# Reordering the tables so a small one comes last, and rewriting the tail: merged last-table products, FM finish, and the non-binary-input check with its flag

A Trainium2 kernel in raw Bass, reviewed for correctness before it was run.

## The reference

~~~python
import numpy as np
import jax
import jax.numpy as jnp
def _softmax(x, axis=-1):
    return jax.nn.softmax(x, axis=axis)
def _gelu(x):
    return jax.nn.gelu(x, approximate=True)
def _silu(x):
    return jax.nn.silu(x)
def _sigmoid(x):
    return jax.nn.sigmoid(x)
def _layernorm(x, axis=-1, eps=1e-05):
    m = jnp.mean(x, axis=axis, keepdims=True)
    v = jnp.var(x, axis=axis, keepdims=True)
    return (x - m) / jnp.sqrt(v + eps)
def _scatter_add(tgt, idx, src, axis=0):
    return tgt.at[idx].add(src)
def _segment_sum(src, seg, n):
    return jax.ops.segment_sum(src, seg, n)
kernel_name = 'mk_rec_standalone_d1_rec_r8_ec5f32'
def setup_inputs(seed: int=0):
    np.random.seed(seed)
    _w = jnp.asarray
    def _rec_inputs():
        import jax
        import jax.numpy as jnp
        _rk = jax.random.key(seed)
        r_x0 = jax.random.bernoulli(jax.random.fold_in(_rk, 1), 1e-05, (1024, 12500)).astype(jnp.float32)
        r_x1 = jax.random.bernoulli(jax.random.fold_in(_rk, 2), 2e-05, (1024, 6250)).astype(jnp.float32)
        r_x2 = jax.random.bernoulli(jax.random.fold_in(_rk, 3), 5e-05, (1024, 2500)).astype(jnp.float32)
        r_x3 = jax.random.bernoulli(jax.random.fold_in(_rk, 4), 0.0001, (1024, 1250)).astype(jnp.float32)
        r_x4 = jax.random.bernoulli(jax.random.fold_in(_rk, 5), 0.0002, (1024, 625)).astype(jnp.float32)
        r_x5 = jax.random.bernoulli(jax.random.fold_in(_rk, 6), 0.0005, (1024, 250)).astype(jnp.float32)
        r_x6 = jax.random.bernoulli(jax.random.fold_in(_rk, 7), 0.001, (1024, 1000)).astype(jnp.float32)
        r_x7 = jax.random.bernoulli(jax.random.fold_in(_rk, 8), 0.002, (1024, 500)).astype(jnp.float32)
        r_x8 = jax.random.bernoulli(jax.random.fold_in(_rk, 9), 0.005, (1024, 200)).astype(jnp.float32)
        r_x9 = jax.random.bernoulli(jax.random.fold_in(_rk, 10), 0.01, (1024, 100)).astype(jnp.float32)
        return (r_x0, r_x1, r_x2, r_x3, r_x4, r_x5, r_x6, r_x7, r_x8, r_x9)
    r_x0, r_x1, r_x2, r_x3, r_x4, r_x5, r_x6, r_x7, r_x8, r_x9 = _rec_inputs()
    def _L0_rec_setup():
        import jax, jax.numpy as jnp
        import numpy as np
        VOCABS = [12500, 6250, 2500, 1250, 625, 250, 1000, 500, 200, 100]
        BATCH = 1024
        EMB_DIM = 64
        key = jax.random.key(seed)
        inp = {}
        for i, v in enumerate(VOCABS):
            key, k_idx, k_w = jax.random.split(key, 3)
            idx = jax.random.randint(k_idx, (BATCH,), 0, v)
            inp[f'x{i}'] = jax.nn.one_hot(idx, v, dtype=jnp.float32)
            inp[f'w{i}'] = jax.random.normal(k_w, (v, EMB_DIM), dtype=jnp.float32) * 0.05
        return inp
    _L0_rec_all = _L0_rec_setup()
    _L0_rec_in = {k: v for k, v in _L0_rec_all.items() if k in ('w0', 'w1', 'w2', 'w3', 'w4', 'w5', 'w6', 'w7', 'w8', 'w9')}
    del _L0_rec_all
    return {'r_x0': r_x0, 'r_x1': r_x1, 'r_x2': r_x2, 'r_x3': r_x3, 'r_x4': r_x4, 'r_x5': r_x5, 'r_x6': r_x6, 'r_x7': r_x7, 'r_x8': r_x8, 'r_x9': r_x9, 'L0_rec_w0': _L0_rec_in['w0'], 'L0_rec_w1': _L0_rec_in['w1'], 'L0_rec_w2': _L0_rec_in['w2'], 'L0_rec_w3': _L0_rec_in['w3'], 'L0_rec_w4': _L0_rec_in['w4'], 'L0_rec_w5': _L0_rec_in['w5'], 'L0_rec_w6': _L0_rec_in['w6'], 'L0_rec_w7': _L0_rec_in['w7'], 'L0_rec_w8': _L0_rec_in['w8'], 'L0_rec_w9': _L0_rec_in['w9']}
def reference(r_x0, r_x1, r_x2, r_x3, r_x4, r_x5, r_x6, r_x7, r_x8, r_x9, L0_rec_w0, L0_rec_w1, L0_rec_w2, L0_rec_w3, L0_rec_w4, L0_rec_w5, L0_rec_w6, L0_rec_w7, L0_rec_w8, L0_rec_w9):
    import jax
    import jax.numpy as jnp
    def _L0_rec_ref(x0, x1, x2, x3, x4, x5, x6, x7, x8, x9, w0, w1, w2, w3, w4, w5, w6, w7, w8, w9):
        import jax, jax.numpy as jnp
        import numpy as np
        VOCABS = [12500, 6250, 2500, 1250, 625, 250, 1000, 500, 200, 100]
        BATCH = 1024
        EMB_DIM = 64
        xs = [x0, x1, x2, x3, x4, x5, x6, x7, x8, x9]
        ws = [w0, w1, w2, w3, w4, w5, w6, w7, w8, w9]
        embs = [jnp.dot(x, w) for x, w in zip(xs, ws)]
        emb_sum = embs[0]
        q_emb = jnp.dot(xs[0] ** 2, ws[0] ** 2)
        for i in range(1, len(xs)):
            emb_sum = emb_sum + embs[i]
            q_emb = q_emb + jnp.dot(xs[i] ** 2, ws[i] ** 2)
        fm_ans = 0.5 * (emb_sum ** 2 - q_emb)
        return jnp.concatenate([fm_ans] + embs, axis=-1)
    y = _L0_rec_ref(r_x0, r_x1, r_x2, r_x3, r_x4, r_x5, r_x6, r_x7, r_x8, r_x9, L0_rec_w0, L0_rec_w1, L0_rec_w2, L0_rec_w3, L0_rec_w4, L0_rec_w5, L0_rec_w6, L0_rec_w7, L0_rec_w8, L0_rec_w9)
    return y
_drawn_inputs = setup_inputs
def setup_inputs(seed=0):
    import zlib
    import numpy as np
    out = dict(_drawn_inputs(seed))
    spreads = {}
    factors = {}
    for name, (base, spread) in spreads.items():
        noise = np.random.default_rng([zlib.crc32(name.encode()), seed]).standard_normal(out[name].shape)
        drawn = base * np.exp(spread * noise) if base else spread * noise
        out[name] = jnp.asarray(drawn.astype(out[name].dtype))
    for name, factor in factors.items():
        out[name] = (out[name] * factor).astype(out[name].dtype)
    return out
~~~

## The kernel before

This version passed the check below.

~~~python
from contextlib import ExitStack
import concourse.bass as bass
from concourse import mybir
ALU = mybir.AluOpType
ACT = mybir.ActivationFunctionType
F32 = mybir.dt.float32
BF16 = mybir.dt.bfloat16
I32 = mybir.dt.int32
P = 128
D = 64
BATCH = 1024
NB = BATCH // P
PARTS = 6
PD = PARTS * D
VOCABS = [12500, 6250, 2500, 1250, 625, 250, 1000, 500, 200, 100]
NT = len(VOCABS)
TILES = [-(-v // P) for v in VOCABS]
FULL = [2, 2, 2, 2]
ORDER = [
    (8, [[1, 1]]),
    (6, [FULL]),
    (7, [[2, 2]]),
    (4, [[2, 2, 1]]),
    (0, [FULL] * 11 + [[2, 2, 1]] * 2),
    (9, [[1]]),
    (5, [[2]]),
    (1, [FULL] * 5 + [[2, 2], [2, 2, 1]]),
    (3, [[2, 2, 2], [2, 2]]),
    (2, [FULL, [2, 2, 2], [2, 2, 1, 1]]),
]
STEPS = [
    ("load", 8), ("load", 6), ("load", 7), ("load", 4), ("load", 0),
    ("head", 8), ("head", 6), ("stage", 8), ("head", 7), ("stage", 6), ("head", 4), ("stage", 7),
    ("head", 0), ("stage", 4), ("load", 9), ("load", 5), ("load", 1),
    ("rest", 0), ("load", 3), ("load", 2), ("head", 9), ("head", 5), ("head", 1), ("stage", 0), ("stage", 9), ("stage", 5),
    ("rest", 1), ("head", 3), ("stage", 1), ("rest", 3), ("head", 2), ("stage", 3), ("rest", 2),
]
IN_ROOM_OF_0 = (2, 3)
SLOTS = 2 * len(FULL)
CHUNK = max(FULL)
GROUP = sum(FULL)
NGROUPS = sum(len(groups) for _, groups in ORDER)
NCHUNKS = sum(len(g) for _, groups in ORDER for g in groups)
class Group:
    def __init__(self, table, chunk, tile, sizes):
        self.table, self.chunk, self.tile, self.sizes = table, chunk, tile, sizes
        self.tiles = sum(sizes)
        self.last = False
        self.split = self.buffer = self.free_after = None
class Table:
    def __init__(self, table, sizes, chunk):
        self.table, self.groups, tile = table, [], 0
        for s in sizes:
            self.groups.append(Group(table, chunk, tile, s))
            chunk, tile = chunk + len(s), tile + sum(s)
        assert tile == TILES[table]
        self.groups[-1].last = True
        self.end = chunk
        pairs = (sizes.count(FULL) - 1) // 2
        self.pairs = pairs if pairs > 1 else 0
        assert all(s == FULL for s in sizes[:1 + 2 * self.pairs]) or not self.pairs
        self.looped = self.groups[1:3] if self.pairs else []
        self.straight = self.groups[1 + 2 * self.pairs:]
def plan():
    tables, chunk = {}, 0
    for t, sizes in ORDER:
        tables[t] = Table(t, sizes, chunk)
        chunk = tables[t].end
    split, shared = 0, []
    for step, t in STEPS:
        if step not in ("head", "rest"):
            continue
        for group in tables[t].groups[:1] if step == "head" else tables[t].groups[1:]:
            group.split, split = split, split + 1
            if len(tables[t].groups) == 1:
                group.buffer = f"parts_of_{t}"
                continue
            group.buffer = f"parts{len(shared) % 2}"
            if group in tables[t].looped:
                group.free_after = group.chunk - len(group.sizes)
            elif len(shared) >= 2:
                group.free_after = shared[-2].chunk + len(shared[-2].sizes)
            shared.append(group)
    return tables
def rec_kernel(nc, xs, ws, out):
    tables = plan()
    w_first = {}
    total = 0
    for t, _ in ORDER:
        if t not in IN_ROOM_OF_0:
            w_first[t] = total
            total += TILES[t]
    at = w_first[0]
    for t in IN_ROOM_OF_0:
        w_first[t] = at
        at += TILES[t]
    assert at <= w_first[0] + TILES[0]
    x_dram = [x.rearrange("(p t) b -> p (t b)", p=P) for x in xs]
    w_dram = [w.rearrange("(p t) d -> p (t d)", p=P) for w in ws]
    with ExitStack() as ctx:
        def sb(name, shape, dt):
            return ctx.enter_context(nc.sbuf_tensor(name, shape, dt))
        def sem(name):
            return ctx.enter_context(nc.semaphore(name))
        sums = ctx.enter_context(nc.psum_tensor("sums", [P, NB, 512], F32))
        w_all = sb("w_all", [P, total * D], F32)
        x_ring = [sb(f"x_ring{s}", [P, CHUNK * BATCH], F32) for s in range(SLOTS)]
        parts = {f"parts{i}": sb(f"parts{i}", [P, GROUP, PD], BF16) for i in range(2)}
        for t, table in tables.items():
            if len(table.groups) == 1:
                name = table.groups[0].buffer
                parts[name] = sb(name, [P, TILES[t], PD], BF16)
        w_now = sb("w_now", [P, GROUP, D], F32)
        w_rest = sb("w_rest", [P, GROUP, D], F32)
        w_square = sb("w_square", [P, GROUP, D], F32)
        q_rest = sb("q_rest", [P, GROUP, D], F32)
        differs = [sb(f"differs{i}", [P, CHUNK * BATCH], mybir.dt.uint8) for i in range(2)]
        odd_counts = sb("odd_counts", [P, NCHUNKS], F32)
        odd_total = sb("odd_total", [P, 1], F32)
        odd_flag = sb("odd_flag", [1, 1], I32)
        ones = sb("ones", [P, 1], F32)
        zeros = sb("zeros", [P, P], BF16)
        stages = [sb(f"stage{i}", [P, NB, PD], F32) for i in range(2)]
        low_sum = sb("low_sum", [P, NB, D], F32)
        emb_sum = sb("emb_sum", [P, NB, D], F32)
        q_low = sb("q_low", [P, NB, D], F32)[:, :, :]
        q_total = sb("q_total", [P, NB, D], F32)
        q_last = sb("q_last", [P, NB, D], F32)
        out_sb = sb("out_sb", [P, NT + 1, NB, D], F32)
        w_landed = [sem(f"w_landed{t}") for t in range(NT)]
        x_landed = [sem(f"x_landed{s}") for s in range(SLOTS)]
        x_multiplied = sem("x_multiplied")
        x_checked = sem("x_checked")
        w_copied = sem("w_copied")
        w_high = sem("w_high")
        w_middle = sem("w_middle")
        w_rested = sem("w_rested")
        squared = sem("squared")
        q_high = sem("q_high")
        q_middle = sem("q_middle")
        q_rested = sem("q_rested")
        w_low = sem("w_low")
        parts_ready = sem("parts_ready")
        constants = sem("constants")
        bank_summed = sem("bank_summed")
        even_copied = sem("even_copied")
        odd_copied = sem("odd_copied")
        combined = sem("combined")
        fm_ready = sem("fm_ready")
        last_emb = sem("last_emb")
        last_q_copied = sem("last_q_copied")
        last_q_summed = sem("last_q_summed")
        q_chain = sem("q_chain")
        emb_added = sem("emb_added")
        q_added = sem("q_added")
        odd_ready = sem("odd_ready")
        odd_summed = sem("odd_summed")
        flag_ready = sem("flag_ready")
        stored = sem("stored")
        gx_landed = sem("gx_landed")
        gw_landed = sem("gw_landed")
        gx_ready = sem("gx_ready")
        g_multiplied = sem("g_multiplied")
        g_added = sem("g_added")
        g_chain = sem("g_chain")
        g_done = sem("g_done")
        block = ctx.enter_context(nc.Block())
        last_stage = stages[(NT - 1) % 2]
        lower, upper = slice(0, NB // 2), slice(NB // 2, NB)
        def run_head(eng, table, step):
            group = table.groups[0]
            step(group, 0, group.chunk, group.split)
        def run_rest(eng, table, step):
            if table.pairs:
                with eng.Fori(0, table.pairs) as i:
                    for group in table.looped:
                        step(group, i, group.chunk + SLOTS * i, group.split + 2 * i)
            for group in table.straight:
                step(group, 0, group.chunk, group.split)
        def wait_whole(eng, n, b):
            if b < NB - 1:
                eng.wait_ge(bank_summed, (NB - 1) * n + b + 1)
            else:
                eng.wait_ge(x_multiplied, tables[ORDER[n][0]].end)
        def w_tiles(group, i):
            at = (w_first[group.table] + group.tile + 2 * group.tiles * i) * D
            return w_all[:, bass.ds(at, group.tiles * D)].rearrange("p (t d) -> p t d", d=D)
        @block.sync
        def _(sp):
            def load(group, i, k, g):
                at = group.tile + 2 * group.tiles * i
                for c, n in enumerate(group.sizes):
                    slot = (group.chunk + c) % SLOTS
                    if group.chunk + c >= SLOTS:
                        sp.wait_ge(x_multiplied, k + (c + 1 - SLOTS))
                        sp.wait_ge(x_checked, k + (c + 1 - SLOTS))
                    sp.dma_start(x_ring[slot][:, 0:n * BATCH],
                                 x_dram[group.table][:, bass.ds(at * BATCH, n * BATCH)]
                                 ).then_inc(x_landed[slot], 16)
                    at = at + n
            for t, _ in ORDER:
                run_head(sp, tables[t], load)
                run_rest(sp, tables[t], load)
            sp.wait_ge(last_emb, 2)
            sp.dma_start(out[ORDER[-1][0] + 1], out_sb[:, ORDER[-1][0] + 1, :, :]).then_inc(stored, 16)
            sp.wait_ge(fm_ready, 1)
            sp.dma_start(out[0], out_sb[:, 0, :, :]).then_inc(stored, 16)
            sp.wait_ge(flag_ready, 1)
            odd = sp.value_load(odd_flag[0:1, 0:1], min_val=0, max_val=P * NCHUNKS * CHUNK * BATCH)
            sp.wait_ge(stored, 16 * (NT + 1))
            with sp.If(odd != 0):
                for t in range(NT):
                    base = sum(TILES[:t])
                    with sp.Fori(0, TILES[t]) as i:
                        sp.wait_ge(g_multiplied, base + i + 1)
                        sp.dma_start(x_ring[0][:, 0:BATCH],
                                     x_dram[t][:, bass.ds(i * BATCH, BATCH)]).then_inc(gx_landed, 16)
                        sp.dma_start(w_rest[:, 0, :], w_dram[t][:, bass.ds(i * D, D)]
                                     ).then_inc(gw_landed, 16)
                sp.wait_ge(g_done, 1)
                for t in range(NT + 1):
                    sp.dma_start(out[t], out_sb[:, t, :, :]).then_inc(stored, 16)
                sp.wait_ge(stored, 2 * 16 * (NT + 1))
        @block.scalar
        def _(act):
            def load(t):
                if t in IN_ROOM_OF_0:
                    act.wait_ge(w_copied, tables[0].groups[-1].split + 1)
                act.dma_start(w_all[:, w_first[t] * D:(w_first[t] + TILES[t]) * D],
                              w_dram[t]).then_inc(w_landed[t], 16)
            def split(group, i, k, g):
                part = parts[group.buffer][:, 0:group.tiles, :]
                if group.free_after is not None:
                    act.wait_ge(x_multiplied, k - (group.chunk - group.free_after))
                act.wait_ge(w_copied, g + 1)
                nc.scalar.activation(part[:, :, 0:D], w_now[:, 0:group.tiles, :], ACT.Copy).then_inc(w_high, 1)
                act.wait_ge(squared, g + 1)
                nc.scalar.activation(part[:, :, 3 * D:4 * D], w_square[:, 0:group.tiles, :],
                                     ACT.Copy).then_inc(q_high, 1)
                act.wait_ge(w_rested, g + 1)
                nc.scalar.activation(part[:, :, D:2 * D], w_rest[:, 0:group.tiles, :],
                                     ACT.Copy).then_inc(w_middle, 1)
                act.wait_ge(q_rested, g + 1)
                nc.scalar.activation(part[:, :, 4 * D:5 * D], q_rest[:, 0:group.tiles, :],
                                     ACT.Copy).then_inc(q_middle, 1)
            def store(n):
                t = ORDER[n][0]
                act.dma_start(out[t + 1], out_sb[:, t + 1, :, :]).then_inc(stored, 16)
            def to_stage(n):
                stage = stages[n % 2]
                if n >= 2:
                    act.wait_ge(emb_added, n - 1)
                    act.wait_ge(q_added, n - 1)
                    store(n - 2)
                for b in range(0, NB, 2):
                    wait_whole(act, n, b)
                    nc.scalar.activation(stage[:, b, :], sums[:, b, 0:PD], ACT.Copy
                                         ).then_inc(even_copied, 1)
            for step, t in STEPS:
                if step == "load":
                    load(t)
                elif step == "head":
                    run_head(act, tables[t], split)
                elif step == "rest":
                    run_rest(act, tables[t], split)
                else:
                    to_stage([u for u, _ in ORDER].index(t))
            for n in range(NT - 3, NT - 1):
                act.wait_ge(emb_added, n + 1)
                store(n)
            for step, banks in enumerate((upper, lower)):
                if step:
                    act.wait_ge(last_emb, 1)
                else:
                    wait_whole(act, NT - 1, NB - 1)
                nc.scalar.activation(last_stage[:, banks, 3 * D:], sums[:, banks, 3 * D:PD],
                                     ACT.Copy).then_inc(last_q_copied, 1)
            act.wait_ge(odd_summed, 1)
            nc.scalar.activation(odd_flag[0:1, 0:1], sums[0:1, NB - 1, PD:PD + 1], ACT.Copy
                                 ).then_inc(flag_ready, 1)
        @block.gpsimd
        def _(pool):
            def split(group, i, k, g):
                part = parts[group.buffer][:, 0:group.tiles, :]
                w = w_now[:, 0:group.tiles, :]
                rest, square = w_rest[:, 0:group.tiles, :], w_square[:, 0:group.tiles, :]
                qrest = q_rest[:, 0:group.tiles, :]
                if group.split:
                    pool.wait_ge(parts_ready, g)
                pool.wait_ge(w_landed[group.table], 16)
                nc.gpsimd.tensor_copy(w, w_tiles(group, i)).then_inc(w_copied, 1)
                pool.wait_ge(w_copied, g + 1)
                nc.gpsimd.tensor_tensor(square, w, w, ALU.mult).then_inc(squared, 1)
                pool.wait_ge(w_high, g + 1)
                nc.gpsimd.tensor_tensor(rest, w, part[:, :, 0:D], ALU.subtract).then_inc(w_rested, 1)
                pool.wait_ge(q_high, g + 1)
                nc.gpsimd.tensor_tensor(qrest, square, part[:, :, 3 * D:4 * D], ALU.subtract
                                        ).then_inc(q_rested, 1)
                pool.wait_ge(w_middle, g + 1)
                nc.gpsimd.tensor_tensor(part[:, :, 2 * D:3 * D], rest, part[:, :, D:2 * D],
                                        ALU.subtract).then_inc(w_low, 1)
                pool.wait_ge(q_middle, g + 1)
                nc.gpsimd.tensor_tensor(part[:, :, 5 * D:6 * D], qrest, part[:, :, 4 * D:5 * D],
                                        ALU.subtract).then_inc(parts_ready, 1)
            def combine_q(n):
                stage = stages[n % 2]
                pool.wait_ge(even_copied, NB // 2 * (n + 1))
                pool.wait_ge(odd_copied, NB // 2 * (n + 1))
                nc.gpsimd.tensor_tensor(q_low, stage[:, :, 4 * D:5 * D], stage[:, :, 5 * D:], ALU.add
                                        ).then_inc(q_chain, 1)
                pool.wait_ge(q_chain, 2 * n + 1)
                nc.gpsimd.tensor_tensor(q_last[:, :, :], q_low, stage[:, :, 3 * D:4 * D], ALU.add
                                        ).then_inc(q_chain, 1)
                pool.wait_ge(q_chain, 2 * n + 2)
                if n == 0:
                    pool.wait_ge(constants, 4)
                nc.gpsimd.tensor_tensor(q_total[:, :, :], q_total[:, :, :], q_last[:, :, :], ALU.add
                                        ).then_inc(q_added, 1)
                pool.wait_ge(q_added, n + 1)
            for step, t in STEPS:
                if step == "head":
                    run_head(pool, tables[t], split)
                elif step == "rest":
                    run_rest(pool, tables[t], split)
                elif step == "stage":
                    combine_q([u for u, _ in ORDER].index(t))
            for step, banks in enumerate((upper, lower)):
                q, part = q_last[:, banks, :], last_stage[:, banks, :]
                pool.wait_ge(last_q_copied, step + 1)
                nc.gpsimd.tensor_tensor(q, part[:, :, 4 * D:5 * D], part[:, :, 5 * D:], ALU.add
                                        ).then_inc(q_chain, 1)
                pool.wait_ge(q_chain, 2 * (NT - 1) + step + 1)
                nc.gpsimd.tensor_tensor(q, q, part[:, :, 3 * D:4 * D], ALU.add
                                        ).then_inc(last_q_summed, 1)
        @block.tensor
        def _(pe):
            def multiply(group, i, k, g):
                part = parts[group.buffer]
                pe.wait_ge(w_low, g + 1)
                pe.wait_ge(parts_ready, g + 1)
                tile = 0
                for c, n in enumerate(group.sizes):
                    slot = (group.chunk + c) % SLOTS
                    pe.wait_ge(x_landed[slot], 16 * ((group.chunk + c) // SLOTS + 1 + i))
                    x = x_ring[slot][:, :].bitcast(BF16).rearrange("p (t b h) -> p t b h", h=2, b=BATCH)
                    for t in range(n):
                        tile += 1
                        whole = group.last and tile == group.tiles
                        for b in range(NB):
                            last = nc.tensor.matmul(sums[:, b, 0:PD], x[:, t, b * P:(b + 1) * P, 1],
                                                    part[:, tile - 1, :], start=False, stop=False,
                                                    skip_group_check=True)
                            if whole and b < NB - 1:
                                last.then_inc(bank_summed, 1)
                    last.then_inc(x_multiplied, 1)
            pe.wait_ge(constants, 1)
            for n, (t, _) in enumerate(ORDER):
                for b in range(NB):
                    if n:
                        pe.wait_ge(odd_copied if b % 2 else even_copied,
                                   NB // 2 * (n - 1) + b // 2 + 1)
                    nc.tensor.matmul(sums[:, b, PD:PD + 1], zeros[:, :], zeros[:, 0:1],
                                     start=True, stop=True, skip_group_check=True)
                run_head(pe, tables[t], multiply)
                run_rest(pe, tables[t], multiply)
            pe.wait_ge(constants, 2)
            pe.wait_ge(last_q_copied, 1)
            pe.wait_ge(last_emb, 2)
            pe.wait_ge(odd_ready, 1)
            nc.tensor.matmul(sums[0:1, NB - 1, PD:PD + 1], odd_total[:, :], ones[:, :], start=True,
                             stop=True, skip_group_check=True).then_inc(odd_summed, 1)
            pe.wait_ge(flag_ready, 1)
            odd = pe.value_load(odd_flag[0:1, 0:1], min_val=0, max_val=P * NCHUNKS * CHUNK * BATCH)
            with pe.If(odd != 0):
                w_tile, wq_tile = w_rest[:, 0, :], w_square[:, 0, :]
                for t in range(NT):
                    base = sum(TILES[:t])
                    with pe.Fori(0, TILES[t]) as i:
                        pe.wait_ge(gx_landed, 16 * (base + i + 1))
                        pe.wait_ge(gw_landed, 16 * (base + i + 1))
                        pe.wait_ge(gx_ready, 2 * (base + i + 1))
                        for b in range(NB):
                            nc.tensor.matmul(sums[:, b, 0:D], x_ring[0][:, b * P:(b + 1) * P],
                                             w_tile, start=True, stop=True, skip_group_check=True)
                            last = nc.tensor.matmul(sums[:, b, D:2 * D], x_ring[1][:, b * P:(b + 1) * P],
                                                    wq_tile, start=False, stop=True,
                                                    skip_group_check=True)
                        last.then_inc(g_multiplied, 1)
        @block.vector
        def _(dve):
            nc.vector.memset(zeros[:, :], 0.0).then_inc(constants, 1)
            nc.vector.memset(ones[:, :], 1.0).then_inc(constants, 1)
            nc.vector.memset(emb_sum[:, :, :], 0.0).then_inc(constants, 1)
            nc.vector.memset(q_total[:, :, :], 0.0).then_inc(constants, 1)
            def check(group, i, k, g):
                for c, n in enumerate(group.sizes):
                    slot = (group.chunk + c) % SLOTS
                    dve.wait_ge(x_landed[slot], 16 * ((group.chunk + c) // SLOTS + 1 + i))
                    if group.chunk + c >= 2:
                        dve.wait_ge(x_checked, k + c - 1)
                    x = x_ring[slot][:, 0:n * BATCH]
                    nc.vector.scalar_tensor_tensor(out=differs[(group.chunk + c) % 2][:, 0:n * BATCH], in0=x, scalar=0.0,
                                                   in1=x, op0=ALU.is_gt, op1=ALU.not_equal,
                                                   accum_out=odd_counts[:, bass.ds(k + c, 1)]
                                                   ).then_inc(x_checked, 1)
            chain = [0]
            def link(ins, done):
                ins.then_inc(done, 1)
                chain[0] += 1
                dve.wait_ge(done, chain[0])
            def to_stage(n):
                if n >= 2:
                    dve.wait_ge(q_added, n - 1)
                for b in range(1, NB, 2):
                    wait_whole(dve, n, b)
                    nc.vector.tensor_copy(stages[n % 2][:, b, :], sums[:, b, 0:PD]
                                          ).then_inc(odd_copied, 1)
            def combine(n):
                t = ORDER[n][0]
                emb, stage = out_sb[:, t + 1, :, :], stages[n % 2]
                if n == 0:
                    dve.wait_ge(constants, 4)
                dve.wait_ge(even_copied, NB // 2 * (n + 1))
                dve.wait_ge(odd_copied, NB // 2 * (n + 1))
                link(nc.vector.tensor_tensor(low_sum[:, :, :], stage[:, :, D:2 * D],
                                             stage[:, :, 2 * D:3 * D], ALU.add), combined)
                link(nc.vector.tensor_tensor(emb, low_sum[:, :, :], stage[:, :, 0:D], ALU.add),
                     combined)
                nc.vector.tensor_tensor(emb_sum[:, :, :], emb_sum[:, :, :], emb, ALU.add
                                        ).then_inc(emb_added, 1)
                dve.wait_ge(emb_added, n + 1)
            waiting = []
            for n, (t, _) in enumerate(ORDER):
                run_head(dve, tables[t], check)
                run_rest(dve, tables[t], check)
                if n < NT - 1:
                    to_stage(n)
                    waiting.append(n)
                    if TILES[ORDER[n + 1][0]] > 2 or len(waiting) == 2:
                        while waiting:
                            combine(waiting.pop(0))
            dve.wait_ge(x_checked, NCHUNKS)
            nc.vector.tensor_reduce(odd_total[:, :], odd_counts[:, :], mybir.AxisListType.X,
                                    ALU.add).then_inc(odd_ready, 1)
            emb = out_sb[:, ORDER[-1][0] + 1, :, :]
            def over_parts(banks):
                nc.vector.tensor_reduce(
                    emb[:, banks, :], sums[:, banks, 0:3 * D].rearrange("p b (k d) -> p b d k", k=3),
                    mybir.AxisListType.X, ALU.add).then_inc(last_emb, 1)
            wait_whole(dve, NT - 1, NB // 2 - 1)
            over_parts(lower)
            dve.wait_ge(last_q_copied, 1)
            over_parts(upper)
            dve.wait_ge(last_emb, 2)
            fm = out_sb[:, 0, :, :]
            link(nc.vector.tensor_tensor(emb_sum[:, :, :], emb_sum[:, :, :], emb, ALU.add), combined)
            link(nc.vector.scalar_tensor_tensor(out=fm, in0=emb_sum[:, :, :], scalar=0.5,
                                                in1=emb_sum[:, :, :], op0=ALU.mult, op1=ALU.mult),
                 combined)
            dve.wait_ge(last_q_summed, 2)
            link(nc.vector.tensor_tensor(q_total[:, :, :], q_total[:, :, :], q_last[:, :, :],
                                         ALU.add), combined)
            nc.vector.scalar_tensor_tensor(out=fm, in0=q_total[:, :, :], scalar=-0.5, in1=fm,
                                           op0=ALU.mult, op1=ALU.add).then_inc(fm_ready, 1)
            dve.wait_ge(flag_ready, 1)
            odd = dve.value_load(odd_flag[0:1, 0:1], min_val=0, max_val=P * NCHUNKS * CHUNK * BATCH)
            with dve.If(odd != 0):
                steps = [0]
                def g_link(ins):
                    ins.then_inc(g_chain, 1)
                    steps[0] += 1
                    dve.wait_ge(g_chain, steps[0])
                q = q_total[:, :, :]
                dve.wait_ge(stored, 16 * (NT + 1))
                dve.wait_ge(x_multiplied, NCHUNKS)
                dve.wait_ge(parts_ready, NGROUPS)
                nc.vector.nop().then_inc(g_multiplied, 1)
                g_link(nc.vector.memset(q, 0.0))
                g_link(nc.vector.memset(emb_sum[:, :, :], 0.0))
                for t in range(NT):
                    base = sum(TILES[:t])
                    emb = out_sb[:, t + 1, :, :]
                    g_link(nc.vector.memset(emb, 0.0))
                    with dve.Fori(0, TILES[t]) as i:
                        dve.wait_ge(gx_landed, 16 * (base + i + 1))
                        dve.wait_ge(gw_landed, 16 * (base + i + 1))
                        w = w_rest[:, 0, :]
                        nc.vector.tensor_tensor(x_ring[1][:, 0:BATCH], x_ring[0][:, 0:BATCH],
                                                x_ring[0][:, 0:BATCH], ALU.mult).then_inc(gx_ready, 1)
                        nc.vector.tensor_tensor(w_square[:, 0, :], w, w, ALU.mult).then_inc(gx_ready, 1)
                        dve.wait_ge(g_multiplied, base + i + 2)
                        nc.vector.tensor_tensor(emb, emb, sums[:, :, 0:D], ALU.add)
                        nc.vector.tensor_tensor(q, q, sums[:, :, D:2 * D], ALU.add).then_inc(g_added, 1)
                        dve.wait_ge(g_added, base + i + 1)
                    g_link(nc.vector.tensor_tensor(emb_sum[:, :, :], emb_sum[:, :, :], emb, ALU.add))
                g_link(nc.vector.tensor_tensor(fm, emb_sum[:, :, :], emb_sum[:, :, :], ALU.mult))
                g_link(nc.vector.tensor_tensor(fm, fm, q, ALU.subtract))
                nc.vector.tensor_scalar(fm, fm, 0.5, None, ALU.mult).then_inc(g_done, 1)
def kernel(**inputs):
    import numpy as _np
    import concourse.bacc as _bacc
    from concourse.bass_utils import run_bass_kernel_spmd as _run
    nc = _bacc.Bacc("TRN2", target_bir_lowering=False, num_devices=1)
    arrays, xs, ws = {}, [], []
    for i, tiles in enumerate(TILES):
        x, w = _np.asarray(inputs[f"r_x{i}"]), _np.asarray(inputs[f"L0_rec_w{i}"])
        pad = ((0, tiles * P - VOCABS[i]), (0, 0))
        for name, a, aps in ((f"in_x{i}_dram", x.T, xs), (f"in_w{i}_dram", w, ws)):
            a = _np.ascontiguousarray(_np.pad(a, pad))
            arrays[name] = a
            aps.append(nc.dram_tensor(name, a.shape, F32, kind="ExternalInput").ap())
    out = nc.dram_tensor("out_0_dram", (NT + 1, P, NB, D), F32, kind="ExternalOutput").ap()
    rec_kernel(nc, xs, ws, out)
    r = _run(nc, [arrays], core_ids=[0])
    got = r.results[0]["out_0_dram"]
    return _np.ascontiguousarray(got.transpose(2, 1, 0, 3).reshape(BATCH, (NT + 1) * D))
~~~

## The change

The change shortens the work left after the last input chunk lands. A four-tile table (7) now goes last, and its three bf16 parts are accumulated by the TensorEngine into one 128-column area (embedding and squared sum), so no staging or recombination is needed. VectorE adds that area straight from PSUM into `emb_sum` and `q_total`, ScalarE copies the embedding out, and the FM result is finished at once. The checks of the last two x chunks and the odd-value total move behind the FM result, off the critical path.

~~~diff
--- before.py
+++ after.py
@@ -18,25 +18,29 @@
 FULL = [2, 2, 2, 2]
 ORDER = [
     (8, [[1, 1]]),
     (6, [FULL]),
-    (7, [[2, 2]]),
     (4, [[2, 2, 1]]),
     (0, [FULL] * 11 + [[2, 2, 1]] * 2),
     (9, [[1]]),
     (5, [[2]]),
     (1, [FULL] * 5 + [[2, 2], [2, 2, 1]]),
     (3, [[2, 2, 2], [2, 2]]),
-    (2, [FULL, [2, 2, 2], [2, 2, 1, 1]]),
+    (2, [FULL, [2, 2, 2], [2, 2, 2]]),
+    (7, [[2, 1, 1]]),
 ]
 STEPS = [
-    ("load", 8), ("load", 6), ("load", 7), ("load", 4), ("load", 0),
-    ("head", 8), ("head", 6), ("stage", 8), ("head", 7), ("stage", 6), ("head", 4), ("stage", 7),
-    ("head", 0), ("stage", 4), ("load", 9), ("load", 5), ("load", 1),
-    ("rest", 0), ("load", 3), ("load", 2), ("head", 9), ("head", 5), ("head", 1), ("stage", 0), ("stage", 9), ("stage", 5),
+    ("load", 8), ("load", 6), ("load", 4), ("load", 0),
+    ("head", 8), ("head", 6), ("stage", 8), ("head", 4), ("stage", 6), ("head", 0), ("stage", 4),
+    ("load", 9), ("load", 5), ("load", 1), ("rest", 0), ("load", 3), ("load", 2), ("load", 7),
+    ("head", 9), ("head", 5), ("head", 1), ("stage", 0), ("stage", 9), ("stage", 5),
     ("rest", 1), ("head", 3), ("stage", 1), ("rest", 3), ("head", 2), ("stage", 3), ("rest", 2),
+    ("head", 7), ("stage", 2),
 ]
 IN_ROOM_OF_0 = (2, 3)
+LAST = ORDER[-1][0]
+assert TILES[LAST] <= 4
+UNCHECKED = 2
 SLOTS = 2 * len(FULL)
 CHUNK = max(FULL)
 GROUP = sum(FULL)
 NGROUPS = sum(len(groups) for _, groups in ORDER)
@@ -147,10 +151,9 @@
         odd_copied = sem("odd_copied")
         combined = sem("combined")
         fm_ready = sem("fm_ready")
         last_emb = sem("last_emb")
-        last_q_copied = sem("last_q_copied")
-        last_q_summed = sem("last_q_summed")
+        half_read = sem("half_read")
         q_chain = sem("q_chain")
         emb_added = sem("emb_added")
         q_added = sem("q_added")
         odd_ready = sem("odd_ready")
@@ -164,9 +167,8 @@
         g_added = sem("g_added")
         g_chain = sem("g_chain")
         g_done = sem("g_done")
         block = ctx.enter_context(nc.Block())
-        last_stage = stages[(NT - 1) % 2]
         lower, upper = slice(0, NB // 2), slice(NB // 2, NB)
         def run_head(eng, table, step):
             group = table.groups[0]
             step(group, 0, group.chunk, group.split)
@@ -200,10 +202,8 @@
                     at = at + n
             for t, _ in ORDER:
                 run_head(sp, tables[t], load)
                 run_rest(sp, tables[t], load)
-            sp.wait_ge(last_emb, 2)
-            sp.dma_start(out[ORDER[-1][0] + 1], out_sb[:, ORDER[-1][0] + 1, :, :]).then_inc(stored, 16)
             sp.wait_ge(fm_ready, 1)
             sp.dma_start(out[0], out_sb[:, 0, :, :]).then_inc(stored, 16)
             sp.wait_ge(flag_ready, 1)
             odd = sp.value_load(odd_flag[0:1, 0:1], min_val=0, max_val=P * NCHUNKS * CHUNK * BATCH)
@@ -267,17 +267,16 @@
                     to_stage([u for u, _ in ORDER].index(t))
             for n in range(NT - 3, NT - 1):
                 act.wait_ge(emb_added, n + 1)
                 store(n)
-            for step, banks in enumerate((upper, lower)):
-                if step:
-                    act.wait_ge(last_emb, 1)
-                else:
-                    wait_whole(act, NT - 1, NB - 1)
-                nc.scalar.activation(last_stage[:, banks, 3 * D:], sums[:, banks, 3 * D:PD],
-                                     ACT.Copy).then_inc(last_q_copied, 1)
+            for step, banks in enumerate((lower, upper)):
+                act.wait_ge(half_read, step + 1)
+                nc.scalar.activation(out_sb[:, LAST + 1, banks, :], sums[:, banks, PD:PD + D], ACT.Copy
+                                     ).then_inc(last_emb, 1)
+            act.wait_ge(last_emb, 2)
+            store(NT - 1)
             act.wait_ge(odd_summed, 1)
-            nc.scalar.activation(odd_flag[0:1, 0:1], sums[0:1, NB - 1, PD:PD + 1], ACT.Copy
+            nc.scalar.activation(odd_flag[0:1, 0:1], sums[0:1, NB - 1, 0:1], ACT.Copy
                                  ).then_inc(flag_ready, 1)
         @block.gpsimd
         def _(pool):
             def split(group, i, k, g):
@@ -323,18 +322,20 @@
                 elif step == "rest":
                     run_rest(pool, tables[t], split)
                 elif step == "stage":
                     combine_q([u for u, _ in ORDER].index(t))
-            for step, banks in enumerate((upper, lower)):
-                q, part = q_last[:, banks, :], last_stage[:, banks, :]
-                pool.wait_ge(last_q_copied, step + 1)
-                nc.gpsimd.tensor_tensor(q, part[:, :, 4 * D:5 * D], part[:, :, 5 * D:], ALU.add
-                                        ).then_inc(q_chain, 1)
-                pool.wait_ge(q_chain, 2 * (NT - 1) + step + 1)
-                nc.gpsimd.tensor_tensor(q, q, part[:, :, 3 * D:4 * D], ALU.add
-                                        ).then_inc(last_q_summed, 1)
         @block.tensor
         def _(pe):
+            def products(bank, x, w, merged):
+                if not merged:
+                    return nc.tensor.matmul(sums[:, bank, 0:PD], x, w, start=False, stop=False,
+                                            skip_group_check=True)
+                for part in (2, 1, 0):
+                    last = nc.tensor.matmul(
+                        sums[:, bank, PD:PD + 2 * D].rearrange("p (m d) -> p m d", m=2), x,
+                        w.rearrange("p (m k d) -> p k m d", m=2, k=3)[:, part], start=False,
+                        stop=False, skip_group_check=True)
+                return last
             def multiply(group, i, k, g):
                 part = parts[group.buffer]
                 pe.wait_ge(w_low, g + 1)
                 pe.wait_ge(parts_ready, g + 1)
@@ -346,11 +347,10 @@
                     for t in range(n):
                         tile += 1
                         whole = group.last and tile == group.tiles
                         for b in range(NB):
-                            last = nc.tensor.matmul(sums[:, b, 0:PD], x[:, t, b * P:(b + 1) * P, 1],
-                                                    part[:, tile - 1, :], start=False, stop=False,
-                                                    skip_group_check=True)
+                            last = products(b, x[:, t, b * P:(b + 1) * P, 1], part[:, tile - 1, :],
+                                            merged=group.table == LAST)
                             if whole and b < NB - 1:
                                 last.then_inc(bank_summed, 1)
                     last.then_inc(x_multiplied, 1)
             pe.wait_ge(constants, 1)
@@ -363,12 +363,10 @@
                                      start=True, stop=True, skip_group_check=True)
                 run_head(pe, tables[t], multiply)
                 run_rest(pe, tables[t], multiply)
             pe.wait_ge(constants, 2)
-            pe.wait_ge(last_q_copied, 1)
             pe.wait_ge(last_emb, 2)
-            pe.wait_ge(odd_ready, 1)
-            nc.tensor.matmul(sums[0:1, NB - 1, PD:PD + 1], odd_total[:, :], ones[:, :], start=True,
+            nc.tensor.matmul(sums[0:1, NB - 1, 0:1], odd_total[:, :], ones[:, :], start=True,
                              stop=True, skip_group_check=True).then_inc(odd_summed, 1)
             pe.wait_ge(flag_ready, 1)
             odd = pe.value_load(odd_flag[0:1, 0:1], min_val=0, max_val=P * NCHUNKS * CHUNK * BATCH)
             with pe.If(odd != 0):
@@ -391,24 +389,28 @@
             nc.vector.memset(zeros[:, :], 0.0).then_inc(constants, 1)
             nc.vector.memset(ones[:, :], 1.0).then_inc(constants, 1)
             nc.vector.memset(emb_sum[:, :, :], 0.0).then_inc(constants, 1)
             nc.vector.memset(q_total[:, :, :], 0.0).then_inc(constants, 1)
+            def check_chunk(group, i, k, c):
+                n, slot = group.sizes[c], (group.chunk + c) % SLOTS
+                dve.wait_ge(x_landed[slot], 16 * ((group.chunk + c) // SLOTS + 1 + i))
+                if group.chunk + c >= 2:
+                    dve.wait_ge(x_checked, k + c - 1)
+                x = x_ring[slot][:, 0:n * BATCH]
+                nc.vector.scalar_tensor_tensor(out=differs[(group.chunk + c) % 2][:, 0:n * BATCH],
+                                               in0=x, scalar=0.0, in1=x, op0=ALU.is_gt,
+                                               op1=ALU.not_equal,
+                                               accum_out=odd_counts[:, bass.ds(k + c, 1)]
+                                               ).then_inc(x_checked, 1)
             def check(group, i, k, g):
-                for c, n in enumerate(group.sizes):
-                    slot = (group.chunk + c) % SLOTS
-                    dve.wait_ge(x_landed[slot], 16 * ((group.chunk + c) // SLOTS + 1 + i))
-                    if group.chunk + c >= 2:
-                        dve.wait_ge(x_checked, k + c - 1)
-                    x = x_ring[slot][:, 0:n * BATCH]
-                    nc.vector.scalar_tensor_tensor(out=differs[(group.chunk + c) % 2][:, 0:n * BATCH], in0=x, scalar=0.0,
-                                                   in1=x, op0=ALU.is_gt, op1=ALU.not_equal,
-                                                   accum_out=odd_counts[:, bass.ds(k + c, 1)]
-                                                   ).then_inc(x_checked, 1)
-            chain = [0]
+                for c in range(len(group.sizes)):
+                    if group.chunk + c < NCHUNKS - UNCHECKED:
+                        check_chunk(group, i, k, c)
+            links = {}
             def link(ins, done):
                 ins.then_inc(done, 1)
-                chain[0] += 1
-                dve.wait_ge(done, chain[0])
+                links[done] = links.get(done, 0) + 1
+                dve.wait_ge(done, links[done])
             def to_stage(n):
                 if n >= 2:
                     dve.wait_ge(q_added, n - 1)
                 for b in range(1, NB, 2):
@@ -438,31 +440,27 @@
                     waiting.append(n)
                     if TILES[ORDER[n + 1][0]] > 2 or len(waiting) == 2:
                         while waiting:
                             combine(waiting.pop(0))
+            dve.wait_ge(q_added, NT - 1)
+            for banks in (lower, upper):
+                wait_whole(dve, NT - 1, banks.stop - 1)
+                nc.vector.tensor_tensor(emb_sum[:, banks, :], sums[:, banks, PD:PD + D],
+                                        emb_sum[:, banks, :], ALU.add)
+                link(nc.vector.tensor_tensor(q_total[:, banks, :], sums[:, banks, PD + D:PD + 2 * D],
+                                             q_total[:, banks, :], ALU.add), half_read)
+            fm = out_sb[:, 0, :, :]
+            link(nc.vector.scalar_tensor_tensor(out=fm, in0=emb_sum[:, :, :], scalar=0.5,
+                                                in1=emb_sum[:, :, :], op0=ALU.mult, op1=ALU.mult),
+                 combined)
+            nc.vector.scalar_tensor_tensor(out=fm, in0=q_total[:, :, :], scalar=-0.5, in1=fm,
+                                           op0=ALU.mult, op1=ALU.add).then_inc(fm_ready, 1)
+            final = tables[LAST].groups[-1]
+            for c in range(len(final.sizes) - UNCHECKED, len(final.sizes)):
+                check_chunk(final, 0, final.chunk, c)
             dve.wait_ge(x_checked, NCHUNKS)
             nc.vector.tensor_reduce(odd_total[:, :], odd_counts[:, :], mybir.AxisListType.X,
                                     ALU.add).then_inc(odd_ready, 1)
-            emb = out_sb[:, ORDER[-1][0] + 1, :, :]
-            def over_parts(banks):
-                nc.vector.tensor_reduce(
-                    emb[:, banks, :], sums[:, banks, 0:3 * D].rearrange("p b (k d) -> p b d k", k=3),
-                    mybir.AxisListType.X, ALU.add).then_inc(last_emb, 1)
-            wait_whole(dve, NT - 1, NB // 2 - 1)
-            over_parts(lower)
-            dve.wait_ge(last_q_copied, 1)
-            over_parts(upper)
-            dve.wait_ge(last_emb, 2)
-            fm = out_sb[:, 0, :, :]
-            link(nc.vector.tensor_tensor(emb_sum[:, :, :], emb_sum[:, :, :], emb, ALU.add), combined)
-            link(nc.vector.scalar_tensor_tensor(out=fm, in0=emb_sum[:, :, :], scalar=0.5,
-                                                in1=emb_sum[:, :, :], op0=ALU.mult, op1=ALU.mult),
-                 combined)
-            dve.wait_ge(last_q_summed, 2)
-            link(nc.vector.tensor_tensor(q_total[:, :, :], q_total[:, :, :], q_last[:, :, :],
-                                         ALU.add), combined)
-            nc.vector.scalar_tensor_tensor(out=fm, in0=q_total[:, :, :], scalar=-0.5, in1=fm,
-                                           op0=ALU.mult, op1=ALU.add).then_inc(fm_ready, 1)
             dve.wait_ge(flag_ready, 1)
             odd = dve.value_load(odd_flag[0:1, 0:1], min_val=0, max_val=P * NCHUNKS * CHUNK * BATCH)
             with dve.If(odd != 0):
                 steps = [0]
~~~

## The check

The check is the build for the chip, then a run in the instruction-level simulator with its race detector on. The run must end, and the outputs must be finite and agree with the reference within bounds. The ways it can end:

A. it passes
B. a data race: two accesses to the same memory (SBUF, PSUM or DRAM) that nothing orders, a PSUM bank conflict among them
C. a semaphore race: a wait that different increments can meet, or an increment or clear that is not ordered with a wait and can change what the wait sees
D. deadlock or hang: instructions wait on each other for ever, whether the build finds the cycle, the simulator stops, or the run times out
E. NaN or inf turns up in an output or on the way
F. wrong values: finite, but they differ from the reference by more than the check allows
G. a read of memory that was never written or still holds another tile's data, or an access out of bounds
H. the build refuses the kernel: no space, an operand or instruction that the hardware rules do not allow, or a check of the builder such as low-precision accumulation
I. the chip stops the program with an error

## The review, before the run

**Least trusted place: the odd-value matmul on TensorE.** It reads `odd_total[:, :]` as its stationary operand. The only writer is VectorE's `tensor_reduce(odd_total[:, :], odd_counts[:, :], ...).then_inc(odd_ready, 1)`.

- The old code had `pe.wait_ge(odd_ready, 1)` before the matmul. The new code deletes it, and no engine waits on `odd_ready` any more.
- The remaining waits are `pe.wait_ge(constants, 2)` and `pe.wait_ge(last_emb, 2)`.
- `last_emb` comes from ScalarE after `act.wait_ge(half_read, step + 1)`. `half_read` is raised by the two `q_total` additions.
- After the second `half_read`, VectorE still runs two 512-element FM instructions, two 1024-element `check_chunk` calls and then the reduce. None of these is behind `last_emb`.
- No path therefore leads from the reduce to the matmul, or from the matmul back to the reduce. The write and the read of `odd_total` are unordered.

By timing the read comes first. ScalarE copies 256 elements per partition, under half a microsecond, and then TensorE goes. VectorE needs several microseconds. `odd_total` has never been written then, so the matmul reads bytes that nothing has written. The root fault is an unordered read and write. A per-instruction NaN check or an uninitialised-read check could report it first.

**Chunk counts.** 2+4+3+50+1+1+25+5+10+3 = 104 = `NCHUNKS`. Tile sums match: table 2 is 8+6+6 = 20, table 7 is 2+1+1 = 4. The last table holds chunks 101 to 103. Chunk 101 is checked in the loop, 102 and 103 at the end.

**Deferred checks.** Slots 6 and 7 get no later load. Their waits are 16·13, which matches 13 loads each. `x_checked` reaches 104. SP's largest wait on it is 96, so the deferral blocks no load.

**PSUM area.** `PD + 2 * D` = 512 columns, exactly one bank. The `start=True` zero matmul writes column 384 and clears the other written bits of that bank, as the Trainium skill's PSUM page describes. Part 2 then adds onto zero in column 384 and overwrites the rest; parts 1 and 0 accumulate. `(m k d)` with m=2, k=3 matches the layout w high/middle/low, then q high/middle/low. Adding small parts first is numerically fine.

**Banks.** VectorE reads banks 0–3 after `bank_summed` ≥ 67 and banks 4–7 after `x_multiplied` ≥ 104. ScalarE reads a half only after VectorE has finished it, so the engines use different banks. The flag matmul on bank 7 follows `last_emb` 2, behind all reads of that bank.

**Accumulators.** `dve.wait_ge(q_added, NT - 1)` needs 9, and `combine_q` runs for n = 0..8. `emb_sum` was waited through `emb_added`. The unsignalled `emb_sum` additions precede the signalled `q_total` additions on the same in-order engine.

**`link`.** Counting per semaphore is needed now: `combined` reaches 18 in `combine` and 19 for the FM product, while `half_read` counts 1 and 2.

**Stores.** ScalarE stores n = 0..6 in `to_stage`, then 7, 8 and 9; SP stores `out[0]`. That gives 11·16 = `16 * (NT + 1)`. `act.wait_ge(last_emb, 2)` guards `store(NT - 1)`.

**Deadlock.** All nine staged tables appear in `STEPS` in the order of `ORDER`. `("head", 7)` uses its own `parts_of_7` and waits for no earlier multiply. `("stage", 2)` needs only table 2's sums and earlier combines. The shared buffers still alternate; table 0's first looped group waits for 9 + 8i, for i ≥ 1 exactly the end of the previous use of `parts1`. No cycle found.

**Space and legality.** No new SBUF tensor is added. Each VectorE addition has one PSUM input and one SBUF input. The 3-D matmul operands step partitions only in dim 0.

Chances: A 3%, B 64%, C 2%, D 3%, E 13%, F 2%, G 11%, H 2%, I 0%.

Forecast: B

## The result

The version read memory that it had not written, or went out of bounds.

~~~text
RuntimeError: Attempt to read data for sbuf tensor odd_total (id: 30) accessed memory that's uninitialized
~~~

## The repair

A later version passed the same check. Against the failing version:

~~~diff
--- before.py
+++ after.py
@@ -365,6 +365,7 @@
                 run_rest(pe, tables[t], multiply)
             pe.wait_ge(constants, 2)
             pe.wait_ge(last_emb, 2)
+            pe.wait_ge(odd_ready, 1)
             nc.tensor.matmul(sums[0:1, NB - 1, 0:1], odd_total[:, :], ones[:, :], start=True,
                              stop=True, skip_group_check=True).then_inc(odd_summed, 1)
             pe.wait_ge(flag_ready, 1)
~~~

## Why

**The fault.** `odd_total` is an SBUF tensor with one writer and one reader. VectorE writes it in `nc.vector.tensor_reduce(odd_total[:, :], odd_counts[:, :], ...).then_inc(odd_ready, 1)`. TensorE reads it as the stationary operand of `nc.tensor.matmul(sums[0:1, NB - 1, 0:1], odd_total[:, :], ones[:, :], ...)`. Nothing else touches it, and no memset gives it a first value. The message names only the tensor, but this matmul is the only instruction that can raise it.

The change did three things to this pair.

- It deleted `pe.wait_ge(odd_ready, 1)`, the one wait on the reduce. After that no engine waits on `odd_ready`.
- It moved the reduce behind the FM result and the two deferred `check_chunk` calls. Before, the reduce stood ahead of the last table's sums on VectorE.
- It moved the producer of `last_emb` from VectorE (`over_parts`) to ScalarE. That semaphore now says nothing about how far VectorE has come beyond `half_read`.

**Order of events.** VectorE raises `half_read` to 2 with its second `q_total` addition. ScalarE is waiting for that in `act.wait_ge(half_read, step + 1)`. It then copies 4 × 64 = 256 elements per partition and raises `last_emb` to 2. `constants` passed 2 long before this, so `pe.wait_ge(last_emb, 2)` is its last gate and the matmul goes.

Meanwhile VectorE still has these in its queue:

- two FM instructions of 8 × 64 = 512 elements;
- the checks of chunks 102 and 103, at 1024 elements each;
- the reduce over 104 counts.

The read came before the first write of `odd_total`, and the simulator stopped with "accessed memory that's uninitialized".

**The repair.** The whole repair is the one line `pe.wait_ge(odd_ready, 1)`. The increment sits on the reduce itself, so the matmul starts only once the totals are written. This is a cure: it puts the missing order between writer and reader. A memset of `odd_total` would at most have removed the uninitialised read, and the flag would still have been computed too early (not run).

The line adds no cycle. VectorE waits for `flag_ready` only after the reduce. The TensorE work that VectorE needs before the reduce (`bank_summed`, `x_multiplied`) stands ahead of the flag matmul in TensorE's code order.

**What needed no repair.** The repair leaves these as they were, and the later version passed:

- the merged products in columns 384 to 511;
- the new table order and `UNCHECKED = 2`;
- the per-semaphore `links`;
- the flag's move from column `PD` to column 0.

The two remaining waits guard other things. `constants` at 2 covers `ones`. `last_emb` at 2 keeps the flag matmul out of bank 7 until ScalarE has read it.

**Not settled.** The run stopped at the read, so it does not show whether the race detector would also have reported this pair.

## On a chip

Yes, it would do harm: by the Trainium skill's architecture overview the engines run in parallel and are ordered only by semaphores, so TensorE would sum whatever bytes `odd_total` then held and the flag would be arbitrary. By the code, a wrong zero skips the exact path for inputs that are not 0 or 1, and a wrong nonzero runs that path for nothing. No chip run is shown.

## The review in hindsight

The review named the cause in full: the deleted `pe.wait_ge(odd_ready, 1)`, the move of `last_emb` to ScalarE, and the reduce still queued behind the FM work and two checks. Listing the one writer and one reader of `odd_total` and looking for any path between them decided it.

The letter was wrong. It chose B at 64% and gave G 11%. The slip is between its own sentences. It wrote "By timing the read comes first" and "`odd_total` has never been written then", then called the root fault "an unordered read and write" and forecast that. It allowed that "an uninitialised-read check could report it first" but gave that little weight.

The code spoke for G. `odd_total` has no memset and is written once in the whole kernel, so a read that runs ahead meets memory the kernel has not written, not an older value of its own. The question was how the failure shows first.

## What to carry to other kernels

When work is moved off the critical path, list every reader of what it produces and check that each still waits on the moved instruction's own semaphore or on a later signal that implies its completion; a semaphore with an increment and no waiter left is a warning. When a semaphore's producer moves to another engine, recheck whatever its waiters relied on it to imply. If the unordered buffer has only one write and no initial value, work out which access comes first: here the read did, and the simulator reported uninitialised memory, not a race.
